# Rescheduling the attention row-maximum units and the first group's maxima transpose across the softmax steps and the expert phase

A Trainium2 kernel in raw Bass, reviewed for correctness before it was run.

## The reference

~~~python
import numpy as np
import jax
import jax.numpy as jnp
def _softmax(x, axis=-1):
    return jax.nn.softmax(x, axis=axis)
def _gelu(x):
    return jax.nn.gelu(x, approximate=True)
def _silu(x):
    return jax.nn.silu(x)
def _sigmoid(x):
    return jax.nn.sigmoid(x)
def _layernorm(x, axis=-1, eps=1e-05):
    m = jnp.mean(x, axis=axis, keepdims=True)
    v = jnp.var(x, axis=axis, keepdims=True)
    return (x - m) / jnp.sqrt(v + eps)
def _scatter_add(tgt, idx, src, axis=0):
    return tgt.at[idx].add(src)
def _segment_sum(src, seg, n):
    return jax.ops.segment_sum(src, seg, n)
kernel_name = 'mk_sandwich_d2_jaxref_r8_a08c00'
def setup_inputs(seed: int=0):
    np.random.seed(seed)
    _w = jnp.asarray
    def _L0_attn_setup():
        import jax, jax.numpy as jnp
        import numpy as np
        D_MODEL = 128
        N_HEADS = 16
        D_HEAD = D_MODEL // N_HEADS
        M_SLOPE = 0.5
        BATCH = 2
        SEQ = 256
        def _alibi_bias(n_heads, seq_len, m, dtype):
            slopes = m ** jnp.arange(n_heads, dtype=dtype)
            pos = jnp.arange(seq_len, dtype=dtype)
            dist = jnp.abs(pos[:, None] - pos[None, :])
            return -dist[None, :, :] * slopes[:, None, None]
        key = jax.random.key(seed)
        k1, k2, k3 = jax.random.split(key, 3)
        x = jax.random.normal(k1, (BATCH, SEQ, D_MODEL), dtype=jnp.float32)
        qkv_w = jax.random.normal(k2, (3 * D_MODEL, D_MODEL), dtype=jnp.float32) * (1.0 / np.sqrt(D_MODEL))
        qkv_b = jnp.zeros((3 * D_MODEL,), dtype=jnp.float32)
        out_w = jax.random.normal(k3, (D_MODEL, D_MODEL), dtype=jnp.float32) * (1.0 / np.sqrt(D_MODEL))
        out_b = jnp.zeros((D_MODEL,), dtype=jnp.float32)
        return {'x': x, 'qkv_w': qkv_w, 'qkv_b': qkv_b, 'out_w': out_w, 'out_b': out_b}
    _L0_attn_in = _L0_attn_setup()
    def _L0_ffn_setup():
        import jax, jax.numpy as jnp
        import numpy as np
        B, S, IN, OUT, E, R = (8, 512, 128, 128, 8, 8)
        LORA_ALPHA = 16
        SCALING = LORA_ALPHA / R
        key = jax.random.key(seed)
        k = jax.random.split(key, 6)
        x = jax.random.normal(k[0], (B, S, IN), dtype=jnp.float32)
        base_w = jax.random.normal(k[1], (OUT, IN), dtype=jnp.float32) * 0.02
        base_b = jnp.zeros((OUT,), dtype=jnp.float32)
        lora_A = jax.random.normal(k[2], (IN, R), dtype=jnp.float32) * 0.02
        lora_B = jax.random.normal(k[3], (E, R, OUT), dtype=jnp.float32) * 0.02
        router_w = jax.random.normal(k[4], (E, IN), dtype=jnp.float32) * 0.02
        router_b = jnp.zeros((E,), dtype=jnp.float32)
        return {'x': x, 'base_w': base_w, 'base_b': base_b, 'lora_A': lora_A, 'lora_B': lora_B, 'router_w': router_w, 'router_b': router_b}
    _L0_ffn_in = _L0_ffn_setup()
    def _L1_attn_setup():
        import jax, jax.numpy as jnp
        from jax import lax
        import numpy as np
        B, T, C = (8, 256, 128)
        ATT_SCALE = 1.0
        LN_EPS = 1e-05
        def _layernorm(x, g, b):
            mu = jnp.mean(x, axis=-1, keepdims=True)
            var = jnp.mean(jnp.square(x - mu), axis=-1, keepdims=True)
            return (x - mu) * lax.rsqrt(var + LN_EPS) * g + b
        def _wkv_scan(k, v, td):
            kT = jnp.swapaxes(k, 0, 1)
            vT = jnp.swapaxes(v, 0, 1)
            def step(carry, kv):
                num, den = carry
                kt, vt = kv
                den = den * td + kt
                num = num * td + kt * vt
                return ((num, den), num / (den + 1e-08))
            z = jnp.zeros((k.shape[0], k.shape[2]), dtype=k.dtype)
            _, wkvT = lax.scan(step, (z, z), (kT, vT))
            return jnp.swapaxes(wkvT, 0, 1)
        def _reference_tuple_inner(x, time_decay, time_mix_k, time_mix_v, time_mix_r, Wk, Wv, Wr, Wo, ln_g, ln_b):
            x = _layernorm(x, ln_g, ln_b)
            last_x = jnp.pad(x[:, :-1], ((0, 0), (1, 0), (0, 0)))
            k = (x * time_mix_k + last_x * (1.0 - time_mix_k)) @ Wk.T
            v = (x * time_mix_v + last_x * (1.0 - time_mix_v)) @ Wv.T
            r = (x * time_mix_r + last_x * (1.0 - time_mix_r)) @ Wr.T
            k = k * ATT_SCALE
            td = jnp.exp(time_decay)
            wkv = _wkv_scan(jnp.exp(k), v, td)
            out = jax.nn.sigmoid(r) * wkv @ Wo.T
            new_state = x[:, -1:]
            return (out, new_state)
        key = jax.random.key(seed)
        ks = jax.random.split(key, 10)
        scale = 1.0 / np.sqrt(C)
        x = jax.random.normal(ks[0], (B, T, C), dtype=jnp.float32)
        Wk = jax.random.normal(ks[1], (C, C), dtype=jnp.float32) * scale
        Wv = jax.random.normal(ks[2], (C, C), dtype=jnp.float32) * scale
        Wr = jax.random.normal(ks[3], (C, C), dtype=jnp.float32) * scale
        Wo = jax.random.normal(ks[4], (C, C), dtype=jnp.float32) * scale
        decay_init = jnp.linspace(0.1, 0.45, C, dtype=jnp.float32)
        time_decay = jnp.log(decay_init / (1.0 - decay_init))
        time_mix_k = jax.random.uniform(ks[5], (1, 1, C), dtype=jnp.float32) * 0.375
        time_mix_v = jax.random.uniform(ks[6], (1, 1, C), dtype=jnp.float32) * 0.5
        time_mix_r = jax.random.uniform(ks[7], (1, 1, C), dtype=jnp.float32) * 0.375
        ln_g = jnp.ones((C,), dtype=jnp.float32)
        ln_b = jnp.zeros((C,), dtype=jnp.float32)
        return {'x': x, 'time_decay': time_decay, 'time_mix_k': time_mix_k, 'time_mix_v': time_mix_v, 'time_mix_r': time_mix_r, 'Wk': Wk, 'Wv': Wv, 'Wr': Wr, 'Wo': Wo, 'ln_g': ln_g, 'ln_b': ln_b}
    _L1_attn_in = _L1_attn_setup()
    def _L1_ffn_setup():
        import jax, jax.numpy as jnp
        import numpy as np
        B, S, D, E, K = (2, 256, 128, 8, 2)
        H = 4 * D
        key = jax.random.key(seed)
        ks = jax.random.split(key, 6)
        x = jax.random.normal(ks[0], (B, S, D), dtype=jnp.float32)
        lim_g = np.sqrt(6.0 / (D + E)).astype(np.float32)
        W_gate = jax.random.uniform(ks[1], (D, E), minval=-lim_g, maxval=lim_g, dtype=jnp.float32)
        lim1 = np.sqrt(1.0 / D).astype(np.float32)
        lim2 = np.sqrt(1.0 / H).astype(np.float32)
        W1 = jax.random.uniform(ks[2], (E, D, H), minval=-lim1, maxval=lim1, dtype=jnp.float32)
        b1 = jax.random.uniform(ks[3], (E, H), minval=-lim1, maxval=lim1, dtype=jnp.float32)
        W2 = jax.random.uniform(ks[4], (E, H, D), minval=-lim2, maxval=lim2, dtype=jnp.float32)
        b2 = jax.random.uniform(ks[5], (E, D), minval=-lim2, maxval=lim2, dtype=jnp.float32)
        return {'x': x, 'W_gate': W_gate, 'W1': W1, 'b1': b1, 'W2': W2, 'b2': b2}
    _L1_ffn_in = _L1_ffn_setup()
    _d = {'L0_attn_x': _L0_attn_in['x'], 'L0_attn_qkv_w': _L0_attn_in['qkv_w'], 'L0_attn_qkv_b': _L0_attn_in['qkv_b'], 'L0_attn_out_w': _L0_attn_in['out_w'], 'L0_attn_out_b': _L0_attn_in['out_b'], 'L0_ffn_base_w': _L0_ffn_in['base_w'], 'L0_ffn_base_b': _L0_ffn_in['base_b'], 'L0_ffn_lora_A': _L0_ffn_in['lora_A'], 'L0_ffn_lora_B': _L0_ffn_in['lora_B'], 'L0_ffn_router_w': _L0_ffn_in['router_w'], 'L0_ffn_router_b': _L0_ffn_in['router_b'], 'L1_attn_time_decay': _L1_attn_in['time_decay'], 'L1_attn_time_mix_k': _L1_attn_in['time_mix_k'], 'L1_attn_time_mix_v': _L1_attn_in['time_mix_v'], 'L1_attn_time_mix_r': _L1_attn_in['time_mix_r'], 'L1_attn_Wk': _L1_attn_in['Wk'], 'L1_attn_Wv': _L1_attn_in['Wv'], 'L1_attn_Wr': _L1_attn_in['Wr'], 'L1_attn_Wo': _L1_attn_in['Wo'], 'L1_attn_ln_g': _L1_attn_in['ln_g'], 'L1_attn_ln_b': _L1_attn_in['ln_b'], 'L1_ffn_W_gate': _L1_ffn_in['W_gate'], 'L1_ffn_W1': _L1_ffn_in['W1'], 'L1_ffn_b1': _L1_ffn_in['b1'], 'L1_ffn_W2': _L1_ffn_in['W2'], 'L1_ffn_b2': _L1_ffn_in['b2']}
    _x0 = _d['L0_attn_x']
    _d['L0_attn_x'] = jax.random.normal(jax.random.fold_in(jax.random.key(seed), 1), (8, 512, 128), dtype=_x0.dtype)
    del _x0
    return _d
def reference(L0_attn_x, L0_attn_qkv_w, L0_attn_qkv_b, L0_attn_out_w, L0_attn_out_b, L0_ffn_base_w, L0_ffn_base_b, L0_ffn_lora_A, L0_ffn_lora_B, L0_ffn_router_w, L0_ffn_router_b, L1_attn_time_decay, L1_attn_time_mix_k, L1_attn_time_mix_v, L1_attn_time_mix_r, L1_attn_Wk, L1_attn_Wv, L1_attn_Wr, L1_attn_Wo, L1_attn_ln_g, L1_attn_ln_b, L1_ffn_W_gate, L1_ffn_W1, L1_ffn_b1, L1_ffn_W2, L1_ffn_b2):
    def _L0_attn_ref(x, qkv_w, qkv_b, out_w, out_b):
        import jax, jax.numpy as jnp
        import numpy as np
        D_MODEL = 128
        N_HEADS = 16
        D_HEAD = D_MODEL // N_HEADS
        M_SLOPE = 0.5
        BATCH = 2
        SEQ = 256
        def _alibi_bias(n_heads, seq_len, m, dtype):
            slopes = m ** jnp.arange(n_heads, dtype=dtype)
            pos = jnp.arange(seq_len, dtype=dtype)
            dist = jnp.abs(pos[:, None] - pos[None, :])
            return -dist[None, :, :] * slopes[:, None, None]
        batch, seq_len, d_model = x.shape
        qkv = x @ qkv_w.T + qkv_b
        qkv = qkv.reshape(batch, seq_len, N_HEADS, 3 * D_HEAD).transpose(0, 2, 1, 3)
        q, k, v = jnp.split(qkv, 3, axis=-1)
        scale = jnp.sqrt(jnp.asarray(D_HEAD, dtype=x.dtype))
        scores = jnp.einsum('bhid,bhjd->bhij', q, k) / scale
        scores = scores + _alibi_bias(N_HEADS, seq_len, M_SLOPE, x.dtype)[None]
        attn = jax.nn.softmax(scores, axis=-1)
        out = jnp.einsum('bhij,bhjd->bhid', attn, v)
        out = out.transpose(0, 2, 1, 3).reshape(batch, seq_len, d_model)
        return out @ out_w.T + out_b
    def _L0_ffn_ref(x, base_w, base_b, lora_A, lora_B, router_w, router_b):
        import jax, jax.numpy as jnp
        import numpy as np
        B, S, IN, OUT, E, R = (8, 512, 128, 128, 8, 8)
        LORA_ALPHA = 16
        SCALING = LORA_ALPHA / R
        result = jnp.einsum('bsd,od->bso', x, base_w) + base_b
        logits = jnp.einsum('bsd,ed->bse', x, router_w) + router_b
        gating = jax.nn.softmax(logits, axis=-1).astype(jnp.bfloat16)
        mid = jnp.einsum('bsd,dr->bsr', x, lora_A)
        lora_out = jnp.einsum('bsr,erd,bse->bsd', mid, lora_B, gating.astype(jnp.float32))
        return result + lora_out * SCALING
    def _L1_attn_ref(x, time_decay, time_mix_k, time_mix_v, time_mix_r, Wk, Wv, Wr, Wo, ln_g, ln_b):
        import jax, jax.numpy as jnp
        from jax import lax
        import numpy as np
        B, T, C = (8, 256, 128)
        ATT_SCALE = 1.0
        LN_EPS = 1e-05
        def _layernorm(x, g, b):
            mu = jnp.mean(x, axis=-1, keepdims=True)
            var = jnp.mean(jnp.square(x - mu), axis=-1, keepdims=True)
            return (x - mu) * lax.rsqrt(var + LN_EPS) * g + b
        def _wkv_scan(k, v, td):
            kT = jnp.swapaxes(k, 0, 1)
            vT = jnp.swapaxes(v, 0, 1)
            def step(carry, kv):
                num, den = carry
                kt, vt = kv
                den = den * td + kt
                num = num * td + kt * vt
                return ((num, den), num / (den + 1e-08))
            z = jnp.zeros((k.shape[0], k.shape[2]), dtype=k.dtype)
            _, wkvT = lax.scan(step, (z, z), (kT, vT))
            return jnp.swapaxes(wkvT, 0, 1)
        def _reference_tuple_inner(x, time_decay, time_mix_k, time_mix_v, time_mix_r, Wk, Wv, Wr, Wo, ln_g, ln_b):
            x = _layernorm(x, ln_g, ln_b)
            last_x = jnp.pad(x[:, :-1], ((0, 0), (1, 0), (0, 0)))
            k = (x * time_mix_k + last_x * (1.0 - time_mix_k)) @ Wk.T
            v = (x * time_mix_v + last_x * (1.0 - time_mix_v)) @ Wv.T
            r = (x * time_mix_r + last_x * (1.0 - time_mix_r)) @ Wr.T
            k = k * ATT_SCALE
            td = jnp.exp(time_decay)
            wkv = _wkv_scan(jnp.exp(k), v, td)
            out = jax.nn.sigmoid(r) * wkv @ Wo.T
            new_state = x[:, -1:]
            return (out, new_state)
        return _reference_tuple_inner(x, time_decay, time_mix_k, time_mix_v, time_mix_r, Wk, Wv, Wr, Wo, ln_g, ln_b)[0]
    def _L1_ffn_ref(x, W_gate, W1, b1, W2, b2):
        import jax, jax.numpy as jnp
        import numpy as np
        B, S, D, E, K = (2, 256, 128, 8, 2)
        H = 4 * D
        gate = jnp.einsum('bsd,de->bse', x, W_gate)
        kth = jax.lax.top_k(gate, K)[0][..., -1:]
        mask = jax.nn.softmax(jnp.where(gate >= kth, gate, -jnp.inf), axis=-1)
        h = jax.nn.relu(jnp.einsum('bsd,edh->bseh', x, W1) + b1)
        y = jnp.einsum('bseh,ehd->bsed', h, W2) + b2
        return (y * mask[..., None]).mean(axis=-2)
    x = L0_attn_x
    x = x + _layernorm(_L0_attn_ref(_layernorm(x, axis=-1), L0_attn_qkv_w, L0_attn_qkv_b, L0_attn_out_w, L0_attn_out_b), axis=-1)
    x = x + _layernorm(_L0_ffn_ref(_layernorm(x, axis=-1), L0_ffn_base_w, L0_ffn_base_b, L0_ffn_lora_A, L0_ffn_lora_B, L0_ffn_router_w, L0_ffn_router_b), axis=-1)
    x = x + _layernorm(_L1_attn_ref(_layernorm(x, axis=-1), L1_attn_time_decay, L1_attn_time_mix_k, L1_attn_time_mix_v, L1_attn_time_mix_r, L1_attn_Wk, L1_attn_Wv, L1_attn_Wr, L1_attn_Wo, L1_attn_ln_g, L1_attn_ln_b), axis=-1)
    x = x + _layernorm(_L1_ffn_ref(_layernorm(x, axis=-1), L1_ffn_W_gate, L1_ffn_W1, L1_ffn_b1, L1_ffn_W2, L1_ffn_b2), axis=-1)
    return x
_drawn_inputs = setup_inputs
def setup_inputs(seed=0):
    import zlib
    import numpy as np
    out = dict(_drawn_inputs(seed))
    spreads = {'L0_attn_qkv_b': (0.0, 0.1),
     'L0_attn_out_b': (0.0, 0.1),
     'L0_ffn_base_b': (0.0, 0.1),
     'L0_ffn_router_b': (0.0, 0.73),
     'L1_attn_ln_g': (1.0, 0.2),
     'L1_attn_ln_b': (0.0, 0.1)}
    factors = {'L0_ffn_router_w': 3.288}
    for name, (base, spread) in spreads.items():
        noise = np.random.default_rng([zlib.crc32(name.encode()), seed]).standard_normal(out[name].shape)
        drawn = base * np.exp(spread * noise) if base else spread * noise
        out[name] = jnp.asarray(drawn.astype(out[name].dtype))
    for name, factor in factors.items():
        out[name] = (out[name] * factor).astype(out[name].dtype)
    return out
~~~

## The kernel before

This version passed the check below.

Parts that the change does not touch are left out, as marked.

~~~python
from contextlib import ExitStack
import numpy as np
import concourse.bass as bass
from concourse import mybir
F32 = mybir.dt.float32
BF16 = mybir.dt.bfloat16
ALU = mybir.AluOpType
ACT = mybir.ActivationFunctionType
AX = mybir.AxisListType
P = 128
BATCH, SEQ, D = 8, 512, 128
NT = SEQ // P
HEADS, DH = 16, 8
HG = 4
GROUPS = HEADS // HG
EXPERTS, HID = 8, 512
HB = HID // P
RANK, LORA_E = 8, 8
LORA_SCALE = 16.0 / RANK
EPS = 1e-5
WKV_EPS = 1e-8
SLOTS = [(0, 0), (0, 1), (1, 0), (1, 1), (0, 2), (2, 0)]
BIAS_ROW = DH * len(SLOTS)
MAX_ROW = BIAS_ROW + 3 * NT
CONST_ROWS = 3 * NT + 2
UNITS = HEADS * NT
LEAD = 16
STEPS = GROUPS * NT
BANK_MAX = (0, 1)
BANK_EXP = (2, 3)
BANK_OUT = 4
BANK_A, BANK_B, BANK_C = 5, 6, 7
EARLY_STEPS = 2
FILL = """lora_mm lora_stats - lora_norm_out lora_res - - wkv_norm - wkv_t
    wkv_mix1 wkv_k wkv_v wkv_den wkv_num wkv_gate wkv_inv - - wkv_out
    wkv_stats wkv_res moe_norm moe_t moe_gate moe_top moe_exp moe_share""".split()
LORA = "lora_t lora_route lora_logits lora_exp lora_outer lora_outer_t".split()
FINISH = ["moe_sum_t", "moe_sum_stats", "moe_res"]
UNITS_E = EXPERTS * HB
BESIDE = {2: (("head_norm3", "i"),), 3: (("heads_t", "i"),), 4: (("attn_mm", "i"),), 5: (("attn_stats", "i"),),
          7: (("attn_res", "i"),), 9: (("lora_norm", "i"),),
          **{11 + 2 * k: ((f, "i"),) for k, f in enumerate(LORA)}}
PREPARE = {12: ("pre_stats",), 15: ("pre_norm",), 19: ("pre_t",), 20: ("qk_mm",), 21: ("qk_scale",),
           22: ("v_mm", "qk_hi"), 24: ("qk_mid",), 26: ("store_parts",)}
ROWS_AT = {0: (0,), **{HB * e - 3: (e,) for e in range(1, EXPERTS)}}
LAST_FROM = 10
FIRST_MAX = 7
def timeline(q, i, n):
    seq = {"q": q, "i": i, "n": n}
    yield "loads", i, n
    started = UNITS_E - LAST_FROM - len(LORA) if i is None else 0
    slots = iter([[(f if k >= started else "-", q, None)] + [(p, n, None) for p in PREPARE.get(k, ())] for k, f in enumerate(FILL)])
    for s in range(EARLY_STEPS, STEPS):
        for h4 in range(HG):
            yield "score", i, (s, h4)
            if h4 % 2:
                yield from next(slots)
            if h4 == 1 and s % NT == 1 and s > NT:
                yield "head_t", i, s // NT - 1
        yield from step_end(i, s)
    yield "share_t", q, None
    yield "weigh", i, STEPS - 1
    yield "stacks", n, None
    yield "head_out", i, GROUPS - 1
    yield "v_bias", n, None
    u = 0
    for k in range(UNITS_E):
        yield "expert", q, k
        if k == 1:
            yield "head_t", i, GROUPS - 1
        if n is not None or k < LAST_FROM:
            for name, who in BESIDE.get(k, ()):
                yield name, seq[who], None
        else:
            yield (LORA + FILL)[k - LAST_FROM], i, None
        if k >= FIRST_MAX:
            left = HG * NT + LEAD - u
            for _ in range(min(left, 2 if left > UNITS_E - k else 1)):
                yield "score_max", n, u
                u += 1
                if u == HG * NT + LEAD // 2:
                    yield "max_t", n, 0
    yield "expert_sum", q, None
    finish = iter([(f, q, None) for f in FINISH])
    for s in range(EARLY_STEPS):
        for h4 in range(HG):
            yield "score", n, (s, h4)
            if h4 % 2 and (f := next(finish, None)):
                yield f
        yield from step_end(n, s)
def step_end(i, s):
    if s > 0:
        yield "weigh", i, s - 1
    if s % NT == 0 and s > 0:
        yield "head_out", i, s // NT - 1
    if s % NT == 1 and s > NT:
        yield "head_norm", i, s // NT - 1
    if s % NT == 2 and s // NT + 1 < GROUPS:
        yield "max_t", i, s // NT + 1
def opening():
    for name in ("first_load", "pre_stats", "pre_norm", "pre_t", "qk_mm", "qk_scale", "v_mm", "qk_hi", "v_bias", "qk_mid",
                 "store_parts", "stacks"):
        yield name, 0, None
    for u in range(HG * NT + LEAD):
        yield "score_max", 0, u
        if u + 1 == HG * NT + LEAD // 2:
            yield "max_t", 0, 0
    for s in range(EARLY_STEPS):
        for h4 in range(HG):
            yield "score", 0, (s, h4)
        yield from step_end(0, s)
    yield "tables", 0, None
def row_bank(b):
    return BANK_MAX[0] if isinstance(b, int) and b >= BATCH - 2 else BANK_C
def run_pieces(order, pieces):
    for name, seq, arg in order:
        if seq is not None and name in pieces:
            pieces[name](seq, arg) if arg is not None else pieces[name](seq)
def rounds(eng, pieces):
    run_pieces(opening(), pieces)
    run_pieces(timeline(None, 0, 1), pieces)
    with eng.Fori(0, BATCH - 2) as q:
        run_pieces(timeline(q, q + 1, q + 2), pieces)
    run_pieces(timeline(BATCH - 2, BATCH - 1, None), pieces)
    run_pieces(timeline(BATCH - 1, None, None), pieces)
def at(b, k, of):
    return b * of + k
def layer_norms_attention_lora_wkv_moe_kernel(nc, t):
    ctx = ExitStack()
    with ctx:
        def sb(name, shape, dt=F32):
            return ctx.enter_context(nc.sbuf_tensor(name, shape, dt))
        def sem(name):
            return ctx.enter_context(nc.semaphore(name))
        ps = ctx.enter_context(nc.psum_tensor("ps", [P, 8, SEQ], F32))
        def bank4(n, w=D):
            return ps[:, n, 0:NT * w].rearrange("p (t w) -> p t w", t=NT)
        ident = sb("ident", [P, P])
        identb = sb("identb", [P, P], BF16)
        diag = sb("diag", [P, HEADS, P], BF16)
        wq, wk, wv, wo = (sb(n, [P, D]) for n in ("wq", "wk", "wv", "wo"))
        bq, bk = sb("bq", [P, 1]), sb("bk", [P, 1])
        bv, bo = sb("bv", [P, D]), sb("bo", [P, D])
        w_rm = sb("w_rm", [P, LORA_E + RANK])
        b_route = sb("b_route", [P, LORA_E])
        w_base = sb("w_base", [P, D])
        lora_b = sb("lora_b", [P, D])
        decay, ln_g, ln_b = sb("decay", [P, 1]), sb("ln_g", [P, 1]), sb("ln_b", [P, 1])
        mix_k, mix_v, mix_r = sb("mix_k", [P, 1]), sb("mix_v", [P, 1]), sb("mix_r", [P, 1])
        wkk, wkv_, wkr, wko = (sb(n, [P, D]) for n in ("wkk", "wkv_", "wkr", "wko"))
        w_gate = sb("w_gate", [P, EXPERTS])
        w1 = sb("w1", [P, EXPERTS, HID])
        w2 = sb("w2", [P, EXPERTS * HB, D])
        b1 = sb("b1", [P, EXPERTS * HB])
        neg_b1 = sb("neg_b1", [P, EXPERTS * HB])
        b2x3 = sb("b2x3", [3 * EXPERTS, D])
        pick = sb("pick", [P, EXPERTS, P], BF16)
        skip = sb("skip", [3 * EXPERTS, D])
        skip_rest = sb("skip_rest", [3 * EXPERTS, 2, D])
        skip_parts = sb("skip_parts", [P, 3, D], BF16)
        ones = sb("ones", [P, SEQ])
        td = sb("td", [P, 1])
        free_marks = sb("free_marks", [P, 4])
        td_row = sb("td_row", [P, SEQ])
        minus_half = sb("minus_half", [P, NT])
        eps = sb("eps", [P, NT])
        x_in = sb("x_in", [P, NT, D])
        x_skip = sb("x_skip", [P, NT, D])
        x_attn = sb("x_attn", [P, NT, D])
        x_res = sb("x_res", [P, NT, D])
        LN = ("a", "ao", "b", "bo", "c", "co", "d", "do")
        stats = {n: sb(f"stats_{n}", [P, NT, 6]) for n in LN}
        moments = {n: sb(f"moments_{n}", [P, NT, 2]) for n in LN}
        var_eps = {n: sb(f"var_eps_{n}", [P, NT]) for n in LN}
        rstd = {n: sb(f"rstd_{n}", [P, NT]) for n in LN}
        normed = {n: sb(f"normed_{n}", [P, NT, D]) for n in LN}
        h_t = {n: sb(f"h_t_{n}", [P, SEQ]) for n in ("a", "b", "d")}
        qk = [sb(f"qk{i}", [P, SEQ]) for i in range(2)]
        qk_rest = [sb(f"qk_rest{i}", [P, SEQ]) for i in range(2)]
        qk_parts = [sb(f"qk_parts{i}", [P, 3, SEQ], BF16) for i in range(2)]
        q_stack = sb("q_stack", [P, HEADS, SEQ], BF16)
        k_stack = sb("k_stack", [P, HEADS, SEQ], BF16)
        v_aug = sb("v_aug", [P, NT, HEADS, 32])
        maxima = sb("maxima", [P, 2, HG * NT])
        max_hi = sb("max_hi", [HG * NT, 2, P], BF16)
        max_lo = sb("max_lo", [HG * NT, 2, P], BF16)
        probs = sb("probs", [P, 2, HG, SEQ])
        heads_t = sb("heads_t", [P, SEQ])
        inv_sum = sb("inv_sum", [P, NT, HG])
        heads = sb("heads", [P, NT, HEADS, DH])
        heads_all_t = sb("heads_all_t", [P, SEQ])
# ... lines 192 to 247 left out
        S = {n: sem(n) for n in names}
# ... lines 249 to 269 left out
        LOADED_PRE, LOADED_ATTN, LOADED = (16 * len(x) for x in (loads_pre, loads_attn, loads))
        SLOT_DMAS = 2 * len(SLOTS) + 1
        def unit(u):
            return u // (HG * NT), u // NT % HG + u // (HG * NT) * HG, u % NT
        @block.sync
        def _(sp):
# ... lines 276 to 278 left out
            def loads_x(i, n=None):
                if i is not None:
                    if not isinstance(i, int) or i > 0:
                        sp.wait_ge(S["res_a"], at(i, 0, 1))
                    fetch(x_skip, i, "x_skip_loaded")
# ... lines 284 to 292 left out
            def build_stacks(b):
                sp.wait_ge(S["parts_stored"], at(b, 1, 1) * 32)
                if not isinstance(b, int) or b > 0:
                    sp.wait_ge(S["pv_done"], at(b - 1, STEPS, STEPS))
                for s, pair in enumerate(SLOTS):
# ... lines 298 to 303 left out
            def max_rows(b, g):
                dst = q_stack[:, HG * g:HG * g + HG, :]
                sp.wait_ge(S["max_lo_s"], at(b, g + 1, GROUPS))
                for k, src in ((0, max_hi), (1, max_lo)):
# ... lines 308 to 376 left out
        def _(act):
# ... lines 378 to 389 left out
            def exps(b, where):
                s, h = where
                if s >= 2 and h == 0:
                    act.wait_ge(S["pv_done"], at(b, s - 1, STEPS))
                n = HG * s + h
                act.wait_ge(S["s2_ready"], at(b, n + 1, UNITS))
                act.activation(probs[:, s % 2, h, :], ps[:, BANK_EXP[n % 2], :], ACT.Exp
                               ).then_inc(S["probs_done"], 1)
# ... lines 398 to 419 left out
            def gate_exps(b):
                act.wait_ge(S["gshift_s"], at(b, 1, 1))
                act.activation(gate_exp[:], gate_sh[:], ACT.Exp).then_inc(S["gexp_s"], 1)
            def shares_transposed(b):
                act.wait_ge(S["share_mm"], at(b, 1, 1))
                act.activation(share_t[:], ps[:, BANK_B, :].bitcast(BF16)[:, 0:SEQ], ACT.Copy
                               ).then_inc(S["share_t_s"], 1)
            def share_rows(b, k):
                for e in ROWS_AT.get(k, ()):
                    act.wait_ge(S["row_mm"], at(b, e + 1, EXPERTS))
                    if e >= 2:
                        act.wait_ge(S["hidden_s"], at(b, HB * (e - 1), UNITS_E))
                    act.activation(share_row[:, e % 2, :], ps[:, row_bank(b), :], ACT.Copy).then_inc(S["row_s"], 1)
            def expert_sum(b):
                act.wait_ge(S["y_mm"], at(b, 1, 1))
                act.activation(moe_t[:], ps[:, BANK_OUT, :], ACT.Copy).then_inc(S["y_s"], 1)
            def tables(b):
                act.wait_ge(S["loaded"], LOADED)
                act.activation(td[:], decay[:], ACT.Exp).then_inc(S["td_done"], 1)
            rounds(act, {
                "tables": tables,
                "pre_t": lambda b: transposed(b, "a"), "qk_hi": high, "qk_mid": middle, "score": exps,
                "head_out": head_out, "heads_t": heads_transposed,
                "lora_t": lambda b: transposed(b, "b"), "lora_exp": route_exps, "lora_outer_t": outer_transposed,
                "wkv_t": wkv_transposed, "wkv_k": exp_keys, "wkv_v": exp_receptance,
                "moe_t": lambda b: transposed(b, "d"), "moe_exp": gate_exps, "share_t": shares_transposed,
                "expert": share_rows, "expert_sum": expert_sum})
        @block.tensor
        def _(pe):
            def mm(out, lhs, rhs, start=True, stop=True, **kw):
                return pe.matmul(out, lhs, rhs, start=start, stop=stop, skip_group_check=True, **kw)
            def tables(b):
                pe.wait_ge(S["loaded"], LOADED)
                pe.wait_ge(S["consts_ready"], 1)
                for n in range(EXPERTS * HB):
                    last = mm(ps[0:3 * EXPERTS, BANK_B, 0:D], b1_col[:, n, :], w2[:, n, :],
                              start=(n == 0), stop=(n == EXPERTS * HB - 1))
                last.then_inc(S["skip_mm"], 1)
            def transposes(b, n, bank, done):
                if isinstance(b, int) and b == 0:
                    pe.wait_ge(S["loaded_pre"], LOADED_PRE)
                pe.wait_ge(S[f"normed_{n}"], at(b, 1, 1))
                for i in range(NT):
                    last = pe.transpose(ps[:, bank, i * P:(i + 1) * P], normed[n][:, i, :], ident[:])
                last.then_inc(S[done], 1)
            def project(b):
                pe.wait_ge(S["ht_a"], at(b, 1, 1))
                if not isinstance(b, int) or b > 0:
                    pe.wait_ge(S["max_lo_s"], at(b - 1, GROUPS, GROUPS))
                mm(ps[:, BANK_MAX[1], :], wq[:], h_t["a"][:]).then_inc(S["qk_mm"], 1)
                mm(ps[:, BANK_A, :], wk[:], h_t["a"][:]).then_inc(S["qk_mm"], 1)
            def project_values(b):
                pe.wait_ge(S["qk_scaled"], at(b, 2, 2))
                for i in range(NT):
                    last = mm(ps[:, BANK_MAX[0], i * D:(i + 1) * D], h_t["a"][:, i * P:(i + 1) * P], wv[:])
                last.then_inc(S["v_mm"], 1)
            def score_max(b, u):
                _, h, i = unit(u)
                bank = ps[:, BANK_MAX[u % 2], :]
                if u == 0:
                    if isinstance(b, int) and b == 0:
                        pe.wait_ge(S["loaded_attn"], LOADED_ATTN)
                    pe.wait_ge(S["stacks_loaded"], at(b, 1, 1) * 16 * SLOT_DMAS)
                    pe.wait_ge(S["v_done"], at(b, 1, 1))
                pe.wait_ge(S["s1_used"], at(b, u + 1, UNITS))
                mm(bank, q_stack[:, h, i * P:(i + 1) * P], k_stack[:, h, :], stop=False)
                mm(bank[:, i * P:(i + 1) * P], identb[:], diag[:, h, :], start=False
                   ).then_inc(S["s1_ready"], 1)
            def max_transpose(b, g):
                pe.wait_ge(S["s1_used"], at(b, 2 + (g + 1) * HG * NT, UNITS))
                if g == 0 and (not isinstance(b, int) or b > 0):
                    pe.wait_ge(S["outer_t_s"], at(b - 1, 1, 1))
                if g >= 2:
                    pe.wait_ge(S["heads_s"], at(b, g - 1, GROUPS))
                pe.transpose(ps[0:HG * NT, BANK_A, 0:P], maxima[:, g % 2, :], ident[:]).then_inc(S["max_mm"], 1)
            def score(b, where):
                s, h4 = where
                u = HG * NT + LEAD + HG * s + h4
                if u < UNITS:
                    score_max(b, u)
                g, j = s // NT, s % NT
                h, n = HG * g + h4, HG * s + h4
                if j == 0 and h4 == 0:
                    pe.wait_ge(S[f"mrow{g % 2}"], at(b, g // 2 + 1, GROUPS // 2) * 32)
                pe.wait_ge(S["probs_done"], at(b, n + 1, UNITS))
                bank = ps[:, BANK_EXP[n % 2], :]
                mm(bank, k_stack[:, h, j * P:(j + 1) * P], q_stack[:, h, :], stop=False)
                mm(bank[:, j * P:(j + 1) * P], identb[:], diag[:, h, :], start=False
                   ).then_inc(S["s2_ready"], 1)
            def weigh_values(b, s):
                g, j = s // NT, s % NT
                pe.wait_ge(S["probs_done"], at(b, 2 + HG * (s + 1), UNITS))
                if j == 0 and g > 0:
                    pe.wait_ge(S["heads_t_s"], at(b, g, GROUPS))
                for r in range(HG):
                    last = mm(ps[32 * r:32 * r + 32, BANK_OUT, :], v_aug[:, j, HG * g + r, :],
                              probs[:, s % 2, r, :], start=(j == 0), stop=(j == NT - 1), tile_position=(0, 32 * r))
                last.then_inc(S["pv_done"], 1)
            def head_transpose(b, g):
                pe.wait_ge(S["heads_t_s"], at(b, g + 1, GROUPS))
                if g > 0:
                    pe.wait_ge(S["heads_s"], at(b, g, GROUPS))
                if g < GROUPS - 1:
                    pe.wait_ge(S["max_lo_s"], at(b, g + 2, GROUPS))
                for i in range(NT):
                    last = pe.transpose(ps[:, BANK_A, i * P:(i + 1) * P], heads_t[:, i * P:(i + 1) * P], ident[:])
                last.then_inc(S["heads_mm"], 1)
            def heads_all(b):
                pe.wait_ge(S["heads_s"], at(b, GROUPS, GROUPS))
                for i in range(NT):
                    last = pe.transpose(ps[:, BANK_A, i * P:(i + 1) * P],
                                        heads[:, i, :, :].rearrange("p h d -> p (h d)"), ident[:])
                last.then_inc(S["heads_all_mm"], 1)
            def project_out(b):
                pe.wait_ge(S["heads_all_s"], at(b, 1, 1))
                for i in range(NT):
                    last = mm(ps[:, BANK_A, i * D:(i + 1) * D], heads_all_t[:, i * P:(i + 1) * P], wo[:])
                last.then_inc(S["attn_mm"], 1)
            def route(b):
                pe.wait_ge(S["ht_b"], at(b, 1, 1))
                for i in range(NT):
                    last = mm(ps[:, BANK_A, i * 16:(i + 1) * 16], h_t["b"][:, i * P:(i + 1) * P], w_rm[:])
                last.then_inc(S["rm_mm"], 1)
            def outer_transpose(b):
                pe.wait_ge(S["outer_s"], at(b, 1, 1))
                for i in range(NT):
                    last = pe.transpose(ps[:, BANK_A, i * P:(i + 1) * P], outer[:, i, :], ident[:])
                last.then_inc(S["outer_mm"], 1)
            def lora_out(b):
                pe.wait_ge(S["outer_t_s"], at(b, 1, 1))
                for i in range(NT):
                    out = ps[:, BANK_B, i * D:(i + 1) * D]
                    mm(out, h_t["b"][:, i * P:(i + 1) * P], w_base[:], stop=False)
                    last = mm(out, outer_t[:, i * P:(i + 1) * P], lora_b[:], start=False)
                last.then_inc(S["lora_mm"], 1)
            def wkv_keys(b):
                pe.wait_ge(S["mix_s"], at(b, 1, 3))
                mm(ps[:, BANK_C, :], wkk[:], mixed[0][:]).then_inc(S["wkv_k_mm"], 1)
            def wkv_values(b):
                pe.wait_ge(S["mix_s"], at(b, 2, 3))
                mm(ps[:, BANK_B, :], wkv_[:], mixed[1][:]).then_inc(S["wkv_v_mm"], 1)
                pe.wait_ge(S["mix_s"], at(b, 3, 3))
                pe.wait_ge(S["expk_s"], at(b, 1, 1))
                mm(ps[:, BANK_C, :], wkr[:], mixed[2][:]).then_inc(S["wkv_r_mm"], 1)
            def wkv_out(b):
                pe.wait_ge(S["wkv_s"], at(b, 1, 1))
                for i in range(NT):
                    last = mm(ps[:, BANK_B, i * D:(i + 1) * D], wkv[:, i * P:(i + 1) * P], wko[:])
                last.then_inc(S["wkvo_mm"], 1)
            def gate(b):
                pe.wait_ge(S["ht_d"], at(b, 1, 1))
                for i in range(NT):
                    last = mm(ps[:, BANK_B, i * EXPERTS:(i + 1) * EXPERTS], h_t["d"][:, i * P:(i + 1) * P], w_gate[:])
                last.then_inc(S["gate_mm"], 1)
            def share_transpose(b):
                pe.wait_ge(S["slo_s"], at(b, 1, 1))
# ... lines 576 to 580 left out
            def down(b, n):
                pe.wait_ge(S["hidden_s"], at(b, n + 1, UNITS_E))
                return mm(ps[:, BANK_OUT, :], w2[:, n, :], hidden[:, n % 2, :], start=False, stop=(n == UNITS_E - 1))
            def expert_block(b, n):
                for e in ROWS_AT.get(n, ()):
# ... lines 586 to 594 left out
                if n == 0:
                    if not isinstance(b, int) or b < BATCH - 1:
                        pe.wait_ge(S["heads_t_s"], at(b + 1, GROUPS, GROUPS))
                    for k in range(3):
# ... lines 599 to 620 left out
        def _(dve):
            dve.memset(q_stack[:].bitcast(mybir.dt.uint32), 0).then_inc(S["cleared_stacks"], 1)
            def tables(b):
# ... lines 624 to 636 left out
                R = 3 * EXPERTS
# ... lines 638 to 641 left out
                dve.tensor_tensor(skip_rest[:, 0, :], skip[:], skip_parts[0:R, 0, :], ALU.subtract
                                  ).then_inc(S["skip_rest"], 1)
                dve.wait_ge(S["skip_rest"], 1)
                dve.tensor_copy(skip_parts[0:R, 1, :], skip_rest[:, 0, :]).then_inc(S["skip_hi"], 1)
                dve.wait_ge(S["skip_hi"], 2)
                dve.tensor_tensor(skip_parts[0:R, 2, :], skip_rest[:, 0, :], skip_parts[0:R, 1, :], ALU.subtract
                                  ).then_inc(S["skip_done"], 1)
            dve.memset(maxima[:], 0.0).then_inc(S["s1_used"], 2)
            dve.memset(free_marks[:, 0:1], 1.0).then_inc(S["probs_done"], 2)
            dve.memset(free_marks[:, 2:3], 1.0).then_inc(S["out_stored"], 16)
            def residual(b):
                return x_in if isinstance(b, int) and b == BATCH - 1 else x_res
            def norm_stats(b, n, src):
                for i in range(NT):
                    last = dve.bn_stats(stats[n][:, i, :], src[:, i, :])
                last.then_inc(S[f"stats_{n}"], 1)
                dve.wait_ge(S["loaded_pre"], LOADED_PRE)
                dve.wait_ge(S[f"stats_{n}"], at(b, 1, 1))
                for i in range(NT):
                    last = dve.bn_aggr(moments[n][:, i, :], stats[n][:, i, :])
                last.then_inc(S[f"moments_{n}"], 1)
            def normalize(b, n, src, scale=None, ready=None):
                if ready is None:
                    scale = rstd[n]
                    dve.wait_ge(S[f"rstd_{n}"], at(b, 1, 1))
                else:
                    dve.wait_ge(*ready)
                for i in range(NT):
                    last = dve.tensor_scalar(normed[n][:, i, :], src[:, i, :], moments[n][:, i, 0:1],
                                             scale[:, i:i + 1], ALU.subtract, ALU.mult)
                last.then_inc(S[f"normed_{n}"], 1)
            def add_residual(b, n, base, out, done):
                dve.wait_ge(S[f"normed_{n}"], at(b, 1, 1))
                dve.tensor_tensor(out[:], base[:], normed[n][:], ALU.add).then_inc(S[done], 1)
                dve.wait_ge(S[done], at(b, 1, 1))
            def scale_qk(b):
                dve.wait_ge(S["qk_mm"], at(b, 1, 2))
                dve.tensor_scalar(qk[0][:], ps[:, BANK_MAX[1], :], bq[:], float(DH) ** -0.5, ALU.add, ALU.mult
                                  ).then_inc(S["qk_scaled"], 1)
                dve.wait_ge(S["qk_mm"], at(b, 2, 2))
                dve.tensor_scalar(qk[1][:], ps[:, BANK_A, :], bk[:], None, ALU.add).then_inc(S["qk_scaled"], 1)
            def bias_values(b):
                if isinstance(b, int) and b == 0:
                    dve.wait_ge(S["cleared"], 1)
                    dve.memset(v_aug[:, :, :, DH:DH + 1], 1.0)
                else:
                    dve.wait_ge(S["pv_done"], at(b - 1, STEPS, STEPS))
                dve.wait_ge(S["v_mm"], at(b, 1, 1))
                for i in range(NT):
                    last = dve.tensor_tensor(v_aug[:, i, :, 0:DH],
                                             ps[:, BANK_MAX[0], i * D:(i + 1) * D].rearrange("p (h d) -> p h d", d=DH),
                                             bv[:].rearrange("p (h d) -> p h d", d=DH), ALU.add)
                last.then_inc(S["v_done"], 1)
            def row_max(b, u):
                g = u // (HG * NT)
                dve.wait_ge(S["s1_ready"], at(b, u + 1, UNITS))
                dve.tensor_reduce(maxima[:, g % 2, u % (HG * NT):u % (HG * NT) + 1], ps[:, BANK_MAX[u % 2], :],
                                  AX.X, ALU.max).then_inc(S["s1_used"], 1)
            def max_parts(b, g):
                src = ps[0:HG * NT, BANK_A, 0:P]
                dve.wait_ge(S["max_mm"], at(b, g + 1, GROUPS))
                if g >= 2:
                    dve.wait_ge(S[f"mrow{g % 2}"], at(b, g // 2, GROUPS // 2) * 32)
                dve.tensor_scalar(max_hi[:, g % 2, :], src, -1.0, None, ALU.mult).then_inc(S["max_hi_s"], 1)
                dve.wait_ge(S["max_hi_s"], at(b, g + 1, GROUPS))
                dve.scalar_tensor_tensor(max_lo[:, g % 2, :], src, -1.0, max_hi[:, g % 2, :], ALU.mult, ALU.subtract
                                         ).then_inc(S["max_lo_s"], 1)
            def head_norm(b, g):
                cols = bank4(BANK_A).rearrange("p t (h c) -> p t h c", c=32)
                dve.wait_ge(S["heads_mm"], at(b, g + 1, GROUPS))
                dve.reciprocal(inv_sum[:], cols[:, :, :, DH]).then_inc(S["inv_s"], 1)
                dve.wait_ge(S["inv_s"], at(b, g + 1, GROUPS))
                dve.tensor_tensor(heads[:, :, HG * g:HG * g + HG, :], cols[:, :, :, 0:DH],
                                  inv_sum[:].unsqueeze(3).to_broadcast([P, NT, HG, DH]), ALU.mult
                                  ).then_inc(S["heads_s"], 1)
            def step_max(b, where):
                s, h4 = where
                u = HG * NT + LEAD + HG * s + h4
                if u < UNITS:
                    row_max(b, u)
            def attn_stats(b):
                dve.wait_ge(S["attn_mm"], at(b, 1, 1))
                for i in range(NT):
                    last = dve.tensor_tensor(attn[:, i, :], ps[:, BANK_A, i * D:(i + 1) * D], bo[:], ALU.add)
                last.then_inc(S["attn_s"], 1)
                dve.wait_ge(S["attn_s"], at(b, 1, 1))
                norm_stats(b, "ao", attn)
            def attn_res(b):
                normalize(b, "ao", attn)
                dve.wait_ge(S["x_skip_loaded"], at(b, 1, 1) * 16)
                add_residual(b, "ao", x_skip, x_attn, "res_a")
                norm_stats(b, "b", x_attn)
            def route_logits(b):
                rm = ps[:, BANK_A, 0:64].rearrange("p (t c) -> p t c", t=NT)
                dve.wait_ge(S["rm_mm"], at(b, 1, 1))
                dve.tensor_tensor(logits[:], rm[:, :, 0:LORA_E],
                                  b_route[:].unsqueeze(1).to_broadcast([P, NT, LORA_E]), ALU.add
                                  ).then_inc(S["logits_s"], 1)
                dve.tensor_scalar(mid[:], rm[:, :, LORA_E:], LORA_SCALE, None, ALU.mult).then_inc(S["mid_s"], 1)
                dve.wait_ge(S["logits_s"], at(b, 1, 1))
                dve.tensor_reduce(route_max[:], logits[:], AX.X, ALU.max).then_inc(S["rmax_s"], 1)
                dve.wait_ge(S["rmax_s"], at(b, 1, 1))
                dve.tensor_tensor(shifted[:], logits[:], route_max[:].unsqueeze(2).to_broadcast([P, NT, LORA_E]),
                                  ALU.subtract).then_inc(S["rshift_s"], 1)
            def route_outer(b):
                dve.wait_ge(S["rexp_s"], at(b, 1, 1))
                dve.tensor_reduce(route_sum[:], route_exp[:], AX.X, ALU.add).then_inc(S["rsum_s"], 1)
                dve.wait_ge(S["rsum_s"], at(b, 1, 1))
                dve.reciprocal(route_inv[:], route_sum[:]).then_inc(S["rinv_s"], 1)
                dve.wait_ge(S["rinv_s"], at(b, 1, 1))
                dve.tensor_tensor(gating[:], route_exp[:], route_inv[:].unsqueeze(2).to_broadcast([P, NT, LORA_E]),
                                  ALU.mult).then_inc(S["gating_s"], 1)
                dve.wait_ge(S["gating_s"], at(b, 1, 1))
                products = outer[:, :, 0:LORA_E * RANK].rearrange("p t (e r) -> p t e r", r=RANK)
                dve.tensor_tensor(products, gating[:].unsqueeze(3).to_broadcast([P, NT, LORA_E, RANK]),
                                  mid[:].unsqueeze(2).to_broadcast([P, NT, LORA_E, RANK]), ALU.mult
                                  ).then_inc(S["outer_s"], 1)
            def lora_stats(b):
                dve.wait_ge(S["lora_mm"], at(b, 1, 1))
                norm_stats(b, "bo", bank4(BANK_B))
            def lora_res(b):
                add_residual(b, "bo", x_attn, residual(b), "res_b")
                norm_stats(b, "c", residual(b))
            last_x, x = xs_t[:, 0:SEQ], xs_t[:, 1:]
            def wkv_mix(b):
                dve.wait_ge(S["xs_s"], at(b, 1, 1))
                dve.tensor_tensor(delta[:], x, last_x, ALU.subtract).then_inc(S["delta_s"], 1)
                dve.wait_ge(S["delta_s"], at(b, 1, 1))
                mix(0, mix_k)
            def mix(i, m):
                    dve.scalar_tensor_tensor(mixed[i][:], delta[:], m[:], last_x, ALU.mult, ALU.add
                                             ).then_inc(S["mix_s"], 1)
            def wkv_mix2(b):
                mix(1, mix_v)
                mix(2, mix_r)
            def wkv_den(b):
                dve.wait_ge(S["expk_s"], at(b, 1, 1))
                dve.wait_ge(S["wkv_v_mm"], at(b, 1, 1))
                dve.tensor_tensor_scan(den[:], td_row[:], exp_k[:], 0.0, ALU.mult, ALU.add).then_inc(S["den_s"], 1)
                dve.tensor_tensor(kv[:], ps[:, BANK_B, :], exp_k[:], ALU.mult).then_inc(S["kv_s"], 1)
            def wkv_num(b):
                dve.wait_ge(S["kv_s"], at(b, 1, 1))
                dve.tensor_tensor_scan(num[:], td_row[:], kv[:], 0.0, ALU.mult, ALU.add).then_inc(S["num_s"], 1)
                dve.wait_ge(S["den_s"], at(b, 1, 1))
                dve.tensor_scalar(den_eps[:], den[:], WKV_EPS, None, ALU.add).then_inc(S["deneps_s"], 1)
            def wkv_gate(b):
                dve.wait_ge(S["expr_s"], at(b, 1, 1))
                dve.wait_ge(S["deneps_s"], at(b, 1, 1))
                dve.scalar_tensor_tensor(den[:], exp_r[:], 1.0, den_eps[:], ALU.add, ALU.mult).then_inc(S["denr_s"], 1)
            def wkv_inverse(b):
                dve.wait_ge(S["denr_s"], at(b, 1, 1))
                dve.reciprocal(den_eps[:], den[:]).then_inc(S["winv_s"], 1)
                dve.wait_ge(S["winv_s"], at(b, 1, 1))
                dve.wait_ge(S["num_s"], at(b, 1, 1))
                dve.tensor_tensor(wkv[:], num[:], den_eps[:], ALU.mult).then_inc(S["wkv_s"], 1)
            def wkv_stats(b):
# ... lines 798 to 868 left out
_OUT = (BATCH, SEQ, D)
def shape_constants():
    def bits(v):
        return (np.ascontiguousarray(v, dtype=np.float32).view(np.uint32) >> 16).astype(np.uint16)
    slopes = 0.5 ** np.arange(HEADS, dtype=np.float64)
    pos = np.arange(P)
# ... lines 875 to 888 left out
    for e in range(EXPERTS):
        for k in range(3):
            pick[k * EXPERTS + e, e, :] = 1.0
    return {"ident": np.eye(P, dtype=np.float32), "identb": bits(np.eye(P)), "diag": diag,
            "q_rows": bits(q_rows), "k_rows": bits(k_rows), "pick": bits(pick)}
def kernel(**inputs):
# ... lines 895 to 920 left out
    t = {k: nc.dram_tensor(f"in_{k}", v.shape, mybir.dt.from_np(v.dtype), kind="ExternalInput").ap()
         for k, v in arrays.items()}
    t.update({k: t[k].bitcast(BF16) for k in ("identb", "diag", "q_rows", "k_rows", "pick")})
    t["out"] = nc.dram_tensor("out", _OUT, F32, kind="ExternalOutput").ap()
    t["parts"] = nc.dram_tensor("qk_parts_dram", (2, 3, P, SEQ), BF16, kind="Internal").ap()
    layer_norms_attention_lora_wkv_moe_kernel(nc, t)
    r = run(nc, [{f"in_{k}": v for k, v in arrays.items()}], core_ids=[0])
    return r.results[0]["out"]
~~~

## The change

The 64 row-maximum units of each sequence used to be spread as 32 ahead of the softmax steps and four in each of steps 0 to 7. A table, `MAX_IN_STEP`, now says how many units each step carries, so the two early steps, which run beside the closing pieces of the expert phase, carry none and steps 2 to 9 carry four each. `max_units` gives the tensor and vector engines the same unit list. The first group's maxima are transposed after 20 units instead of 24, so its rows reach the query stack sooner.

~~~diff
--- before.py
+++ after.py
@@ -23,9 +23,8 @@
 BIAS_ROW = DH * len(SLOTS)
 MAX_ROW = BIAS_ROW + 3 * NT
 CONST_ROWS = 3 * NT + 2
 UNITS = HEADS * NT
-LEAD = 16
 STEPS = GROUPS * NT
 BANK_MAX = (0, 1)
 BANK_EXP = (2, 3)
 BANK_OUT = 4
@@ -44,8 +43,11 @@
            22: ("v_mm", "qk_hi"), 24: ("qk_mid",), 26: ("store_parts",)}
 ROWS_AT = {0: (0,), **{HB * e - 3: (e,) for e in range(1, EXPERTS)}}
 LAST_FROM = 10
 FIRST_MAX = 7
+MAX_IN_STEP = (0, 0, 4, 4, 4, 4, 4, 4, 4, 4)
+UNITS_BEFORE = UNITS - sum(MAX_IN_STEP)
+FIRST_GROUP_AT = HG * NT + 4
 def timeline(q, i, n):
     seq = {"q": q, "i": i, "n": n}
     yield "loads", i, n
     started = UNITS_E - LAST_FROM - len(LORA) if i is None else 0
@@ -73,13 +75,13 @@
                 yield name, seq[who], None
         else:
             yield (LORA + FILL)[k - LAST_FROM], i, None
         if k >= FIRST_MAX:
-            left = HG * NT + LEAD - u
+            left = UNITS_BEFORE - u
             for _ in range(min(left, 2 if left > UNITS_E - k else 1)):
                 yield "score_max", n, u
                 u += 1
-                if u == HG * NT + LEAD // 2:
+                if u == FIRST_GROUP_AT:
                     yield "max_t", n, 0
     yield "expert_sum", q, None
     finish = iter([(f, q, None) for f in FINISH])
     for s in range(EARLY_STEPS):
@@ -96,15 +98,19 @@
     if s % NT == 1 and s > NT:
         yield "head_norm", i, s // NT - 1
     if s % NT == 2 and s // NT + 1 < GROUPS:
         yield "max_t", i, s // NT + 1
+def max_units(s, h4):
+    if s >= len(MAX_IN_STEP) or h4 >= MAX_IN_STEP[s]:
+        return ()
+    return (UNITS_BEFORE + sum(MAX_IN_STEP[:s]) + h4,)
 def opening():
     for name in ("first_load", "pre_stats", "pre_norm", "pre_t", "qk_mm", "qk_scale", "v_mm", "qk_hi", "v_bias", "qk_mid",
                  "store_parts", "stacks"):
         yield name, 0, None
-    for u in range(HG * NT + LEAD):
+    for u in range(UNITS_BEFORE):
         yield "score_max", 0, u
-        if u + 1 == HG * NT + LEAD // 2:
+        if u + 1 == FIRST_GROUP_AT:
             yield "max_t", 0, 0
     for s in range(EARLY_STEPS):
         for h4 in range(HG):
             yield "score", 0, (s, h4)
@@ -493,10 +499,9 @@
                     pe.wait_ge(S["heads_s"], at(b, g - 1, GROUPS))
                 pe.transpose(ps[0:HG * NT, BANK_A, 0:P], maxima[:, g % 2, :], ident[:]).then_inc(S["max_mm"], 1)
             def score(b, where):
                 s, h4 = where
-                u = HG * NT + LEAD + HG * s + h4
-                if u < UNITS:
+                for u in max_units(s, h4):
                     score_max(b, u)
                 g, j = s // NT, s % NT
                 h, n = HG * g + h4, HG * s + h4
                 if j == 0 and h4 == 0:
@@ -715,10 +720,9 @@
                                   inv_sum[:].unsqueeze(3).to_broadcast([P, NT, HG, DH]), ALU.mult
                                   ).then_inc(S["heads_s"], 1)
             def step_max(b, where):
                 s, h4 = where
-                u = HG * NT + LEAD + HG * s + h4
-                if u < UNITS:
+                for u in max_units(s, h4):
                     row_max(b, u)
             def attn_stats(b):
                 dve.wait_ge(S["attn_mm"], at(b, 1, 1))
                 for i in range(NT):
~~~

## The check

The check is the build for the chip, then a run in the instruction-level simulator with its race detector on. The run must end, and the outputs must be finite and agree with the reference within bounds. The ways it can end:

A. it passes
B. a data race: two accesses to the same memory (SBUF, PSUM or DRAM) that nothing orders, a PSUM bank conflict among them
C. a semaphore race: a wait that different increments can meet, or an increment or clear that is not ordered with a wait and can change what the wait sees
D. deadlock or hang: instructions wait on each other for ever, whether the build finds the cycle, the simulator stops, or the run times out
E. NaN or inf turns up in an output or on the way
F. wrong values: finite, but they differ from the reference by more than the check allows
G. a read of memory that was never written or still holds another tile's data, or an access out of bounds
H. the build refuses the kernel: no space, an operand or instruction that the hardware rules do not allow, or a check of the builder such as low-precision accumulation
I. the chip stops the program with an error

## The review, before the run

**Unit counts.** `MAX_IN_STEP` sums to 32, so `UNITS_BEFORE` is 32. `max_units(s, h4)` gives 32..63 over steps 2 to 9, each once. `score` on PE and `step_max` on DVE iterate the same tuple, so `s1_ready` and `s1_used` still count 64 per sequence. Safe.

**Later groups.** `max_t` for groups 1, 2 and 3 comes at the ends of steps 2, 6 and 10. It waits for `s1_used` at 2 + 16(g+1), which is 32, 48 and 64 units done. The units done there are 36, 52 and 64. Safe.

**`maxima` reuse.** Unit 32 (group 2, half 0) is written at step 2, long after DVE's `max_parts(0)` waited on `max_mm`. Unit 48 (group 3, half 1) is written at step 6, after group 1's transpose at step 2. Safe.

**Banks 0 and 1.** Units now run to step 9. `qk_mm` is in slot 20, which is step 12. `max_transpose(3)` at step 10 already makes PE wait for all 64 row maxima. The visible fill pieces in steps 8 and 9 use `BANK_B` and `BANK_C`. Safe.

**`mrow` waits.** `score` at steps 8 and 12 needs groups 2 and 3, transposed at steps 6 and 10. `head_t` at steps 5, 9 and 13 needs `max_lo_s` at 2, 3 and 4, produced at steps 2, 6 and 10. Safe.

**First group's transpose: the place that deserves the least trust.** `max_transpose` with g = 0 and b > 0 runs `pe.wait_ge(S["outer_t_s"], at(b - 1, 1, 1))`. The wait protects `BANK_A`, which the previous sequence's LoRA outer transpose also uses. ACT's `outer_transposed` must raise that semaphore after PE's `outer_transpose` has filled the bank. PE takes its stream in order, so `outer_transpose` of sequence b − 1 must precede `max_transpose(b, 0)` in the timeline.

`BESIDE` puts the six `LORA` pieces at k = 11, 13, 15, 17, 19 and 21. `lora_outer_t` is therefore at k = 21.

The unit pacing starts at `FIRST_MAX` = 7 with `left` = 32 and gives two units while `left > UNITS_E - k`:
- k = 7..13 give two each, because 32 > 25 and so on down to 20 > 19. This makes u = 14.
- At k = 14, 18 > 18 is false, so one unit follows per k: u = 15 at k = 14, 16 at k = 15, 20 at k = 19, 24 at k = 23.

The old trigger, u == 24, fell at k = 23, after `lora_outer_t`. The new trigger, `u == FIRST_GROUP_AT` = 20, falls at k = 19, two blocks before it.

The first timeline with such a wait is `timeline(None, 0, 1)`. At k = 19 PE reaches `max_transpose(1, 0)` and waits for `outer_t_s` >= 1. Only sequence 0's outer transpose can lead to that count, and PE issues it at k = 21, behind the wait. ACT then waits for `outer_mm`, and DVE waits for `max_mm` in `max_parts(1, 0)`. The cycle closes on PE itself, so timing cannot rescue it. An extra initial credit on `outer_t_s` is not plausible, since `lora_out` waits for `at(b, 1, 1)` on the same counter as its data guard.

The opening escapes because b = 0 skips the wait. The PE piece table is not shown, but ACT's names `lora_outer_t` for the evacuation, and only a different PE name would change the order.

**Numerics, shapes and layouts.** No operand, shape or dtype changes.

Chances: A 4%, B 2%, C 1%, D 91%, E 0.5%, F 0.5%, G 0.5%, H 0.5%, I 0%.

Forecast: D

## The result

The version deadlocked.

~~~text
DeadlockException: Deadlock detected!
simulate(): machine quiescent with 66 timeline(s) still parked — deadlock:
  core 0 I-148: parked on SemWait { wait: SyncWait { sync_type: semaphore, id: 176, ant_name: Some("max_lo_s"), wait_mode: sem_ge_imm, wait_value: Some(5), wait_reg: None }, receive_overhead_ns: 0 }
  core 0 I-1932: parked on DeviceAcquire { device: Engine { engine: PE, component: WAIT_STAGE }, role: OTHER, parts: DeviceParts { mask: 65535, mode: 0 } }
  core 0 I-1932: parked on SemWait { wait: SyncWait { sync_type: semaphore, id: 204, ant_name: Some("outer_t_s"), wait_mode: sem_ge_imm, wait_value: Some(1), wait_reg: None }, receive_overhead_ns: 29 }
  core 0 I-1934: parked on DeviceAcquire { device: Engine { engine: PE, component: WAIT_STAGE }, role: OTHER, parts: DeviceParts { mask: 65535, mode: 0 } }
  core 0 I-1935: parked on DeviceAcquire { device: Engine { engine: PE, component: WAIT_STAGE }, role: OTHER, parts: DeviceParts { mask: 65535, mode: 0 } }
  core 0 I-1937: parked on DeviceAcquire { device: Engine { engine: PE, component: WAIT_STAGE }, role: OTHER, parts: DeviceParts { mask: 65535, mode: 0 } }
  core 0 I-1938: parked on DeviceAcquire { device: Engine { engine: PE, component: WAIT_STAGE }, role: OTHER, parts: DeviceParts { mask: 65535, mode: 0 } }
  core 0 I-1939: parked on DeviceAcquire { device: Engine { engine: PE, component: WAIT_STAGE }, role: OTHER, parts: DeviceParts { mask: 65535, mode: 0 } }
  core 0 I-1940: parked on DeviceAcquire { device: Engine { engine: PE, component: WAIT_STAGE }, role: OTHER, parts: DeviceParts { mask: 65535, mode: 0 } }
  core 0 I-1942: parked on DeviceAcquire { device: Engine { engine: PE, component: WAIT_STAGE }, role: OTHER, parts: DeviceParts { mask: 65535, mode: 0 } }
  core 0 I-1954: parked on DeviceAcquire { device: Engine { engine: PE, component: WAIT_STAGE }, role: OTHER, parts: DeviceParts { mask: 65535, mo
~~~

## The repair

A later version passed the same check. Against the failing version:

~~~diff
--- before.py
+++ after.py
@@ -40,19 +40,19 @@
           7: (("attn_res", "i"),), 9: (("lora_norm", "i"),),
           **{11 + 2 * k: ((f, "i"),) for k, f in enumerate(LORA)}}
 PREPARE = {12: ("pre_stats",), 15: ("pre_norm",), 19: ("pre_t",), 20: ("qk_mm",), 21: ("qk_scale",),
            22: ("v_mm", "qk_hi"), 24: ("qk_mid",), 26: ("store_parts",)}
 ROWS_AT = {0: (0,), **{HB * e - 3: (e,) for e in range(1, EXPERTS)}}
 LAST_FROM = 10
 FIRST_MAX = 7
 MAX_IN_STEP = (0, 0, 4, 4, 4, 4, 4, 4, 4, 4)
 UNITS_BEFORE = UNITS - sum(MAX_IN_STEP)
-FIRST_GROUP_AT = HG * NT + 4
+FIRST_GROUP_AT = 22
 def timeline(q, i, n):
     seq = {"q": q, "i": i, "n": n}
     yield "loads", i, n
     started = UNITS_E - LAST_FROM - len(LORA) if i is None else 0
     slots = iter([[(f if k >= started else "-", q, None)] + [(p, n, None) for p in PREPARE.get(k, ())] for k, f in enumerate(FILL)])
     for s in range(EARLY_STEPS, STEPS):
         for h4 in range(HG):
             yield "score", i, (s, h4)
             if h4 % 2:
@@ -74,20 +74,20 @@
             for name, who in BESIDE.get(k, ()):
                 yield name, seq[who], None
         else:
             yield (LORA + FILL)[k - LAST_FROM], i, None
         if k >= FIRST_MAX:
             left = UNITS_BEFORE - u
             for _ in range(min(left, 2 if left > UNITS_E - k else 1)):
                 yield "score_max", n, u
                 u += 1
-                if u == FIRST_GROUP_AT:
-                    yield "max_t", n, 0
+            if k == FIRST_GROUP_AT:
+                yield "max_t", n, 0
     yield "expert_sum", q, None
     finish = iter([(f, q, None) for f in FINISH])
     for s in range(EARLY_STEPS):
         for h4 in range(HG):
             yield "score", n, (s, h4)
             if h4 % 2 and (f := next(finish, None)):
                 yield f
         yield from step_end(n, s)
 def step_end(i, s):
@@ -103,19 +103,19 @@
     if s >= len(MAX_IN_STEP) or h4 >= MAX_IN_STEP[s]:
         return ()
     return (UNITS_BEFORE + sum(MAX_IN_STEP[:s]) + h4,)
 def opening():
     for name in ("first_load", "pre_stats", "pre_norm", "pre_t", "qk_mm", "qk_scale", "v_mm", "qk_hi", "v_bias", "qk_mid",
                  "store_parts", "stacks"):
         yield name, 0, None
     for u in range(UNITS_BEFORE):
         yield "score_max", 0, u
-        if u + 1 == FIRST_GROUP_AT:
+        if u + 1 == HG * NT + 4:
             yield "max_t", 0, 0
     for s in range(EARLY_STEPS):
         for h4 in range(HG):
             yield "score", 0, (s, h4)
         yield from step_end(0, s)
     yield "tables", 0, None
 def row_bank(b):
     return BANK_MAX[0] if isinstance(b, int) and b >= BATCH - 2 else BANK_C
 def run_pieces(order, pieces):
~~~

## Which parts matter

Each of these was run through the same check:

- only the part of the repair at lines 49 to 49 (from `FIRST_GROUP_AT = HG * NT + 4`) of the failing version: passed the check
- only the part of the repair at lines 83 to 84 (from `if u == FIRST_GROUP_AT:`) of the failing version: deadlocked, as before
- only the part of the repair at lines 112 to 112 (from `if u + 1 == FIRST_GROUP_AT:`) of the failing version: deadlocked, as before

## Why

**The fault.** The line `FIRST_GROUP_AT = HG * NT + 4` sets the trigger to 20. The line `if u == FIRST_GROUP_AT:` then yields `max_t` for the next sequence inside the expert loop, too early in the tensor engine's own stream.

`max_transpose` with g = 0 and b > 0 waits, after its wait on `s1_used`, at `pe.wait_ge(S["outer_t_s"], at(b - 1, 1, 1))`. It writes `BANK_A`, which the previous sequence's `outer_transpose` also fills. ACT's piece under `lora_outer_t` evacuates that bank, so the wait needs `outer_transpose` of sequence b − 1 to have been issued earlier.

**The arithmetic.** `left` starts at 32 at k = 7. Blocks k = 7 to 13 carry two units each, which makes u = 14. From k = 14 on there is one unit per block, so u = k + 1 at the end of the block. The count reaches 20 at k = 19.

`BESIDE` places the `LORA` pieces at 11, 13, 15, 17, 19 and 21, so `lora_outer` is at k = 19 and `lora_outer_t` at k = 21. The former trigger, 24, came at k = 23.

**Order of events.** The first such timeline is `timeline(None, 0, 1)`. In PE's code order the waiter, `max_transpose(1, 0)`, comes at k = 19. The holder, `outer_transpose(0)`, comes at k = 21, behind it on the same engine.

The waiter needs `outer_t_s` to reach `at(0, 1, 1)` = 1, and only sequence 0's outer transpose leads to that. PE never gets there. This is I-1932, parked on `outer_t_s` with value 1, with later PE instructions parked on the `WAIT_STAGE`.

The other printed wait fits. `max_rows(1, 0)` on the sync engine waits for `max_lo_s` at `at(1, 1, 4)` = 5. DVE's `max_parts(1, 0)` raises that only after `max_mm`, which the blocked transpose would have raised. `opening()` escapes because the wait is skipped for b = 0.

**The repair.** The runs of parts decide.
- `FIRST_GROUP_AT = 22` alone passed. With the trigger still on u, the count 22 is reached at k = 21, and the `BESIDE` piece of that block is yielded before its units. The transpose then follows `lora_outer_t`.
- The `if k == FIRST_GROUP_AT:` part alone deadlocked. It meets k = 20, still one block early.
- The `opening()` part alone deadlocked. The constant is still 20, so it changes nothing.

The failing trigger at the end of k = 20 and the passing one in k = 21 bracket the missing piece. Between them lie only expert block 21, `lora_outer_t` and one `score_max` unit.

The new constant cures the fault. The wait and its producer both remain, and the producer now comes first in the stream. In the full repair `max_t` moves to k = 22, counted in the same loop index as `BESIDE`; this makes its place after `lora_outer_t` independent of how units are paced. The 16 units that it waits for on `s1_used` must still be paced to come before it; 23 have been by the end of k = 22. Replacing the constant in `opening()` by `HG * NT + 4` only keeps that transpose where it was.

`MAX_IN_STEP`, `UNITS_BEFORE` and `max_units` did not cause the deadlock. `UNITS_BEFORE` is 32, as `HG * NT + LEAD` was, and all three stay unchanged in the version that passes.

**Not settled.** The tool text breaks off, so where DVE and ACT were parked is not printed. PE's table of pieces and the body of ACT's `outer_transposed` are left out; that PE's `outer_transpose` is under `lora_outer_t`, and that ACT's piece raises `outer_t_s`, is inferred from ACT's table and from the bracket above.

## On a chip

A chip would hang too, by the code: the tensor engine would wait for a semaphore that depends on an instruction later in its own stream. The Trainium skill's "TensorE: Matmul & The Clock Gate" says that matmuls stay in program order and only weight loads are pulled ahead, and "Debugging Trainium Hangs" names unsatisfiable waits as a cause of hangs, and says that an execute which outlives its timeout is reported as `NRT_TIMEOUT` or as status 1204. Not run on a chip.

## The review in hindsight

The review was right in letter and cause. The deciding step was to turn the new trigger from a unit count into a loop index. It paced `left` against `UNITS_E - k`, found u = 20 at k = 19, and set that against `lora_outer_t` at k = 21 in `BESIDE`. It also showed why the old value was safe, with 24 at k = 23.

It then placed waiter and holder on the same engine, in code order, in the first timeline that has the wait. That is why timing could be excluded. The printed wait on `outer_t_s` with value 1 matches its number exactly.

It said openly that PE's piece table was not printed and relied on ACT's name for the evacuation. The runs of parts agree with that reading. The sections that it closed as safe, on unit counts, later groups and `mrow` waits, are consistent with the passing version, which keeps the same `MAX_IN_STEP`. No real flaw is seen.

## What to carry to other kernels

When a change moves a piece earlier in an engine's stream, list every wait inside that piece and find each producer's place in the same timeline, not only the data count that the change was about. Where every producer that could meet the wait depends on a later instruction of the same engine, no timing can save it. Where one piece is triggered by a unit counter and its prerequisite by a loop index, convert both to one index before comparing them; here 20 units meant block 19, and the prerequisite was in block 21.
